# Rescheduling the mid-table lookups and late small picks into the early layer-1 loop, with a new layout for the `lot` overlays

A Trainium2 kernel in raw Bass, reviewed for correctness before it was run.

## The reference

~~~python
import numpy as np
import jax
import jax.numpy as jnp
def _softmax(x, axis=-1):
    return jax.nn.softmax(x, axis=axis)
def _gelu(x):
    return jax.nn.gelu(x, approximate=True)
def _silu(x):
    return jax.nn.silu(x)
def _sigmoid(x):
    return jax.nn.sigmoid(x)
def _layernorm(x, axis=-1, eps=1e-05):
    m = jnp.mean(x, axis=axis, keepdims=True)
    v = jnp.var(x, axis=axis, keepdims=True)
    return (x - m) / jnp.sqrt(v + eps)
def _scatter_add(tgt, idx, src, axis=0):
    return tgt.at[idx].add(src)
def _segment_sum(src, seg, n):
    return jax.ops.segment_sum(src, seg, n)
kernel_name = 'mk_dlrm_tower_d1_rec_r8_78c79f'
def setup_inputs(seed: int=0):
    np.random.seed(seed)
    _w = jnp.asarray
    def _rec_inputs():
        import jax
        import jax.numpy as jnp
        _tk = jax.random.key(seed)
        dense_ctx = jax.random.normal(jax.random.fold_in(_tk, 190), (2048, 16), jnp.float32)
        ids = jnp.stack([jax.random.randint(jax.random.fold_in(_tk, 200 + f), (2048,), 0, v, jnp.int32) for f, v in enumerate([1250, 1250, 125000, 1250, 1250, 1250, 1000, 12500, 1000, 1000, 1250, 125000, 125000, 12500, 12500, 12500, 12500, 1000, 1000, 1250, 1000, 1250, 1250, 12500, 1000, 12500, 1000, 12500, 1000, 1000, 1000, 1000])], axis=1)
        tbl_0 = 0.05 * jax.random.normal(jax.random.fold_in(_tk, 500 + 0), (1250, 64), jnp.float32)
        tbl_1 = 0.05 * jax.random.normal(jax.random.fold_in(_tk, 500 + 1), (1250, 64), jnp.float32)
        tbl_2 = 0.05 * jax.random.normal(jax.random.fold_in(_tk, 500 + 2), (125000, 64), jnp.float32)
        tbl_3 = 0.05 * jax.random.normal(jax.random.fold_in(_tk, 500 + 3), (1250, 64), jnp.float32)
        tbl_4 = 0.05 * jax.random.normal(jax.random.fold_in(_tk, 500 + 4), (1250, 64), jnp.float32)
        tbl_5 = 0.05 * jax.random.normal(jax.random.fold_in(_tk, 500 + 5), (1250, 64), jnp.float32)
        tbl_6 = 0.05 * jax.random.normal(jax.random.fold_in(_tk, 500 + 6), (1000, 64), jnp.float32)
        tbl_7 = 0.05 * jax.random.normal(jax.random.fold_in(_tk, 500 + 7), (12500, 64), jnp.float32)
        tbl_8 = 0.05 * jax.random.normal(jax.random.fold_in(_tk, 500 + 8), (1000, 64), jnp.float32)
        tbl_9 = 0.05 * jax.random.normal(jax.random.fold_in(_tk, 500 + 9), (1000, 64), jnp.float32)
        tbl_10 = 0.05 * jax.random.normal(jax.random.fold_in(_tk, 500 + 10), (1250, 64), jnp.float32)
        tbl_11 = 0.05 * jax.random.normal(jax.random.fold_in(_tk, 500 + 11), (125000, 64), jnp.float32)
        tbl_12 = 0.05 * jax.random.normal(jax.random.fold_in(_tk, 500 + 12), (125000, 64), jnp.float32)
        tbl_13 = 0.05 * jax.random.normal(jax.random.fold_in(_tk, 500 + 13), (12500, 64), jnp.float32)
        tbl_14 = 0.05 * jax.random.normal(jax.random.fold_in(_tk, 500 + 14), (12500, 64), jnp.float32)
        tbl_15 = 0.05 * jax.random.normal(jax.random.fold_in(_tk, 500 + 15), (12500, 64), jnp.float32)
        tbl_16 = 0.05 * jax.random.normal(jax.random.fold_in(_tk, 500 + 16), (12500, 64), jnp.float32)
        tbl_17 = 0.05 * jax.random.normal(jax.random.fold_in(_tk, 500 + 17), (1000, 64), jnp.float32)
        tbl_18 = 0.05 * jax.random.normal(jax.random.fold_in(_tk, 500 + 18), (1000, 64), jnp.float32)
        tbl_19 = 0.05 * jax.random.normal(jax.random.fold_in(_tk, 500 + 19), (1250, 64), jnp.float32)
        tbl_20 = 0.05 * jax.random.normal(jax.random.fold_in(_tk, 500 + 20), (1000, 64), jnp.float32)
        tbl_21 = 0.05 * jax.random.normal(jax.random.fold_in(_tk, 500 + 21), (1250, 64), jnp.float32)
        tbl_22 = 0.05 * jax.random.normal(jax.random.fold_in(_tk, 500 + 22), (1250, 64), jnp.float32)
        tbl_23 = 0.05 * jax.random.normal(jax.random.fold_in(_tk, 500 + 23), (12500, 64), jnp.float32)
        tbl_24 = 0.05 * jax.random.normal(jax.random.fold_in(_tk, 500 + 24), (1000, 64), jnp.float32)
        tbl_25 = 0.05 * jax.random.normal(jax.random.fold_in(_tk, 500 + 25), (12500, 64), jnp.float32)
        tbl_26 = 0.05 * jax.random.normal(jax.random.fold_in(_tk, 500 + 26), (1000, 64), jnp.float32)
        tbl_27 = 0.05 * jax.random.normal(jax.random.fold_in(_tk, 500 + 27), (12500, 64), jnp.float32)
        tbl_28 = 0.05 * jax.random.normal(jax.random.fold_in(_tk, 500 + 28), (1000, 64), jnp.float32)
        tbl_29 = 0.05 * jax.random.normal(jax.random.fold_in(_tk, 500 + 29), (1000, 64), jnp.float32)
        tbl_30 = 0.05 * jax.random.normal(jax.random.fold_in(_tk, 500 + 30), (1000, 64), jnp.float32)
        tbl_31 = 0.05 * jax.random.normal(jax.random.fold_in(_tk, 500 + 31), (1000, 64), jnp.float32)
        _rk = jax.random.fold_in(_tk, 7)
        W_top1 = 0.0441942 * jax.random.normal(jax.random.fold_in(_tk, 801), (512, 512), jnp.float32)
        W_top2 = 0.0441942 * jax.random.normal(jax.random.fold_in(_tk, 802), (512, 256), jnp.float32)
        W_top3 = 0.0625 * jax.random.normal(jax.random.fold_in(_tk, 803), (256, 1), jnp.float32)
        b_top1 = jnp.zeros((512,), jnp.float32)
        b_top2 = jnp.zeros((256,), jnp.float32)
        return (dense_ctx, ids, tbl_0, tbl_1, tbl_2, tbl_3, tbl_4, tbl_5, tbl_6, tbl_7, tbl_8, tbl_9, tbl_10, tbl_11, tbl_12, tbl_13, tbl_14, tbl_15, tbl_16, tbl_17, tbl_18, tbl_19, tbl_20, tbl_21, tbl_22, tbl_23, tbl_24, tbl_25, tbl_26, tbl_27, tbl_28, tbl_29, tbl_30, tbl_31, W_top1, b_top1, W_top2, b_top2, W_top3)
    dense_ctx, ids, tbl_0, tbl_1, tbl_2, tbl_3, tbl_4, tbl_5, tbl_6, tbl_7, tbl_8, tbl_9, tbl_10, tbl_11, tbl_12, tbl_13, tbl_14, tbl_15, tbl_16, tbl_17, tbl_18, tbl_19, tbl_20, tbl_21, tbl_22, tbl_23, tbl_24, tbl_25, tbl_26, tbl_27, tbl_28, tbl_29, tbl_30, tbl_31, W_top1, b_top1, W_top2, b_top2, W_top3 = _rec_inputs()
    def _L0_rec_setup():
        import jax, jax.numpy as jnp
        import numpy as np
        NUM_FIELDS = 32
        BATCH = 2048
        EMBED_DIM = 64
        _pairs = np.array([(i, j) for i in range(NUM_FIELDS - 1) for j in range(i + 1, NUM_FIELDS)], dtype=np.int32)
        ROW = jnp.asarray(_pairs[:, 0])
        COL = jnp.asarray(_pairs[:, 1])
        key = jax.random.key(seed)
        x = jax.random.normal(key, (BATCH, NUM_FIELDS, EMBED_DIM), dtype=jnp.float32)
        return {'x': x}
    _L0_rec_all = _L0_rec_setup()
    _L0_rec_in = {k: v for k, v in _L0_rec_all.items() if k in ()}
    del _L0_rec_all
    return {'dense_ctx': dense_ctx, 'ids': ids, 'tbl_0': tbl_0, 'tbl_1': tbl_1, 'tbl_2': tbl_2, 'tbl_3': tbl_3, 'tbl_4': tbl_4, 'tbl_5': tbl_5, 'tbl_6': tbl_6, 'tbl_7': tbl_7, 'tbl_8': tbl_8, 'tbl_9': tbl_9, 'tbl_10': tbl_10, 'tbl_11': tbl_11, 'tbl_12': tbl_12, 'tbl_13': tbl_13, 'tbl_14': tbl_14, 'tbl_15': tbl_15, 'tbl_16': tbl_16, 'tbl_17': tbl_17, 'tbl_18': tbl_18, 'tbl_19': tbl_19, 'tbl_20': tbl_20, 'tbl_21': tbl_21, 'tbl_22': tbl_22, 'tbl_23': tbl_23, 'tbl_24': tbl_24, 'tbl_25': tbl_25, 'tbl_26': tbl_26, 'tbl_27': tbl_27, 'tbl_28': tbl_28, 'tbl_29': tbl_29, 'tbl_30': tbl_30, 'tbl_31': tbl_31, 'W_top1': W_top1, 'b_top1': b_top1, 'W_top2': W_top2, 'b_top2': b_top2, 'W_top3': W_top3}
def reference(dense_ctx, ids, tbl_0, tbl_1, tbl_2, tbl_3, tbl_4, tbl_5, tbl_6, tbl_7, tbl_8, tbl_9, tbl_10, tbl_11, tbl_12, tbl_13, tbl_14, tbl_15, tbl_16, tbl_17, tbl_18, tbl_19, tbl_20, tbl_21, tbl_22, tbl_23, tbl_24, tbl_25, tbl_26, tbl_27, tbl_28, tbl_29, tbl_30, tbl_31, W_top1, b_top1, W_top2, b_top2, W_top3):
    import jax
    import jax.numpy as jnp
    def _L0_rec_ref(x):
        import jax, jax.numpy as jnp
        import numpy as np
        NUM_FIELDS = 32
        BATCH = 2048
        EMBED_DIM = 64
        _pairs = np.array([(i, j) for i in range(NUM_FIELDS - 1) for j in range(i + 1, NUM_FIELDS)], dtype=np.int32)
        ROW = jnp.asarray(_pairs[:, 0])
        COL = jnp.asarray(_pairs[:, 1])
        s = jnp.sum(x, axis=-1)
        return s[:, ROW] * s[:, COL]
    e = jnp.stack([tbl_0[ids[:, 0]], tbl_1[ids[:, 1]], tbl_2[ids[:, 2]], tbl_3[ids[:, 3]], tbl_4[ids[:, 4]], tbl_5[ids[:, 5]], tbl_6[ids[:, 6]], tbl_7[ids[:, 7]], tbl_8[ids[:, 8]], tbl_9[ids[:, 9]], tbl_10[ids[:, 10]], tbl_11[ids[:, 11]], tbl_12[ids[:, 12]], tbl_13[ids[:, 13]], tbl_14[ids[:, 14]], tbl_15[ids[:, 15]], tbl_16[ids[:, 16]], tbl_17[ids[:, 17]], tbl_18[ids[:, 18]], tbl_19[ids[:, 19]], tbl_20[ids[:, 20]], tbl_21[ids[:, 21]], tbl_22[ids[:, 22]], tbl_23[ids[:, 23]], tbl_24[ids[:, 24]], tbl_25[ids[:, 25]], tbl_26[ids[:, 26]], tbl_27[ids[:, 27]], tbl_28[ids[:, 28]], tbl_29[ids[:, 29]], tbl_30[ids[:, 30]], tbl_31[ids[:, 31]]], axis=1)
    z = _L0_rec_ref(e)
    z = z.reshape(z.shape[0], -1)
    h = jnp.concatenate([z, dense_ctx], axis=1)
    h = jnp.maximum(h @ W_top1 + b_top1, 0.0)
    h = jnp.maximum(h @ W_top2 + b_top2, 0.0)
    y = h @ W_top3
    return y
_drawn_inputs = setup_inputs
def setup_inputs(seed=0):
    import zlib
    import numpy as np
    out = dict(_drawn_inputs(seed))
    spreads = {'b_top1': (0.0, 0.1), 'b_top2': (0.0, 0.1)}
    factors = {}
    for name, (base, spread) in spreads.items():
        noise = np.random.default_rng([zlib.crc32(name.encode()), seed]).standard_normal(out[name].shape)
        drawn = base * np.exp(spread * noise) if base else spread * noise
        out[name] = jnp.asarray(drawn.astype(out[name].dtype))
    for name, factor in factors.items():
        out[name] = (out[name] * factor).astype(out[name].dtype)
    return out
~~~

## The kernel before

This version passed the check below.

~~~python
from contextlib import ExitStack
import numpy as np
import concourse.bass as bass
from concourse import mybir
F32 = mybir.dt.float32
BF16 = mybir.dt.bfloat16
I32 = mybir.dt.int32
U32 = mybir.dt.uint32
ALU = mybir.AluOpType
ACT = mybir.ActivationFunctionType
AX = mybir.AxisListType
P = 128
BATCH = 2048
D = 64
TILES = BATCH // P
GROUPS = 4
GT = TILES // GROUPS
GB = GT * P
ROWS = [1250, 1250, 125000, 1250, 1250, 1250, 1000, 12500, 1000, 1000, 1250, 125000, 125000, 12500, 12500,
        12500, 12500, 1000, 1000, 1250, 1000, 1250, 1250, 12500, 1000, 12500, 1000, 12500, 1000, 1000, 1000, 1000]
FIELDS = len(ROWS)
NMID = 3
SMALL = sorted((f for f in range(FIELDS) if ROWS[f] < 2000), key=lambda f: -ROWS[f])
MIDDLE = [f for f in range(FIELDS) if 2000 <= ROWS[f] < 20000]
LARGE = [f for f in range(FIELDS) if ROWS[f] >= 20000]
GATHERED = LARGE + MIDDLE[NMID:]
NSMALL = len(SMALL)
NSTREAM = NSMALL + NMID
NFIRST = 2
NLAST = len(GATHERED) - NFIRST
ORDER = SMALL + GATHERED[:NFIRST] + MIDDLE[:NMID] + GATHERED[NFIRST:]
MID0 = NSMALL + NFIRST
LAST0 = MID0 + NMID
HALF = P // 2
QA, QB = 20, 16
PACKS_A = -(-sum(ROWS[f] > HALF * QB for f in SMALL) // 2)
PACKS_B = -(-(NSMALL - 2 * PACKS_A) // 2)
PACKS = PACKS_A + PACKS_B
NA, NB = 2 * PACKS_A, NSMALL - 2 * PACKS_A
SROWS = PACKS_A * QA + PACKS_B * QB
CA_COLS = NA * QA
SCOLS = CA_COLS + NB * QB
SCOLS_PAD = 2 * SROWS
CHUNKS = 4
CROWS = SROWS // CHUNKS
QM = -(-12500 // P)
SLOT = QM * D
assert SROWS == 2 * QM and SROWS % CHUNKS == 0 and QA * HALF >= 1250 and QB * HALF >= 1000
Q = [QA] * NA + [QB] * NB + [QM] * NMID
FROWS = 3 * NSTREAM + 2
FPAD = 96
ONE = 3 * NSTREAM
assert FROWS <= FPAD
FEAT_BATCHES = [(0, GT), (GT, TILES - GT)]
FEAT_BANKS = [(0, 0, GT), (1, 0, GT), (0, GT, 6), (0, GT + 6, 6), (1, GT, 6), (1, GT + 6, 6)]
FEAT_NEEDS = [1, 2, 3, 3, 4, 4]
FEAT_BESIDE = {9: (2, 3), 12: (4, 5)}
DENSE = 16
H1, H2 = 512, 256
K1 = FIELDS * (FIELDS - 1) // 2 + DENSE
EARLY = K1 // 2
KE = EARLY // P
MT1, MT2 = H1 // P, H2 // P
EARLY_J = next(j for j in range(FIELDS) if DENSE + (j + 1) * j // 2 >= EARLY)
assert EARLY_J == NSMALL + 1 and K1 == 512
MAGIC = 1.5 * 2.0 ** 23
def pair_col(j):
    return DENSE + j * (j - 1) // 2
def pack_span(k):
    if k < PACKS_A:
        return 2 * QA * k, 2 * QA * (k + 1)
    a = CA_COLS + 2 * QB * (k - PACKS_A)
    return a, min(a + 2 * QB, SCOLS)
HOT_ORDER = [("small", g) for g in range(GROUPS)] + [("mid", k) for k in range(NMID)]
PICK_ORDER = [("small", g) for g in range(GROUPS)] + [("mid", k) for k in range(NMID)]
def hot_before(item):
    return sum((PACKS + GT) if kind == "small" else 2 * GROUPS for kind, _ in HOT_ORDER[:HOT_ORDER.index(item)])
def hot_after(item):
    return hot_before(item) + ((PACKS + GT) if item[0] == "small" else 2 * GROUPS)
def picks_after(item):
    return GROUPS * (PICK_ORDER.index(item) + 1)
def mid_hots_beside(g, m):
    k = (1, NMID, 2, 3)[g]
    return [(k, i) for i in (2 * m, 2 * m + 1)] if k < NMID else []
MID_PICKS = {(1, 2): 0, (2, 2): 1, (3, 3): 2}
def l1_done(u):
    return MT1 * (u + 1) if u < GROUPS else MT1 * GROUPS + (MT1 + MT2) * (u - GROUPS) + MT1
def dlrm_tower(nc, dense, ids, qconst, hotc, maskc, small, mids, big, w1, b1, w2, b2, w3, out):
    ctx = ExitStack()
    with ctx:
        def sb(name, shape, dt):
            return ctx.enter_context(nc.sbuf_tensor(name, shape, dt))
        def ps(name, shape, dt=F32):
            return ctx.enter_context(nc.psum_tensor(name, shape, dt))
        def sem(name):
            return ctx.enter_context(nc.semaphore(name))
        slots = sb("slots", [P, 2, SLOT], F32)
        lot = sb("lot", [P, 2 * SLOT], F32)
        small_sb = lot[:, :].rearrange("p (r d) -> p r d", d=D)
        h1part = lot[:, 0:MT1 * BATCH].rearrange("p (m b) -> p m b", m=MT1)
        h1T = lot[:, MT1 * BATCH:MT1 * BATCH + 2 * MT1 * GB].rearrange("p (u m b) -> p u m b", u=2, m=MT1)
        n_ft = TILES * FPAD // 2
        featA, featB = (slots[:, 1, i * n_ft:(i + 1) * n_ft].bitcast(BF16).rearrange(
            "p (t f) -> p t f", t=TILES) for i in (0, 1))
        n_id = TILES * NSTREAM
        tmp = [slots[:, 0, i * n_id:(i + 1) * n_id].rearrange("p (t f) -> p t f", t=TILES) for i in range(3)]
        h2T = slots[:, 1, 0:MT2 * GB].rearrange("p (m b) -> p m b", m=MT2)
        zL = slots[:, 1, MT2 * GB:MT2 * GB + GT * EARLY].rearrange("p (t k) -> p t k", t=GT)
        ids_sb = sb("ids_sb", [P, TILES, FIELDS], I32)
        q_sb = sb("q_sb", [P, 2, NSTREAM], F32)
        featAT = sb("featAT", [FPAD, BATCH], BF16)
        featBT = sb("featBT", [FPAD, BATCH], BF16)
        hotc_sb = sb("hotc_sb", [FROWS, (PACKS + NMID) * P], BF16)
        maskc_sb = sb("maskc_sb", [FROWS, SCOLS + NMID * QM], BF16)
        ident = sb("ident", [P, P], F32)
        identb = sb("identb", [P, P], BF16)
        sums = sb("sums", [P, SROWS], F32)
        rest = sb("rest", [P, SROWS], F32)
        parts = sb("parts", [P, 3, SCOLS_PAD], BF16)
        msums = sb("msums", [P, QM], F32)
        mparts = sb("mparts", [P, 2, 3, QM], BF16)
        n_hot = PACKS * GB // 2
        area = sb("area", [P, 2 * n_hot], F32)
        hots = [(area, area, lot, lot)[g][:, g % 2 * n_hot:(g % 2 + 1) * n_hot].bitcast(BF16).rearrange(
            "p (k b) -> p k b", k=PACKS) for g in range(GROUPS)]
        zE = area[:, 0:TILES * EARLY].rearrange("p (t k) -> p t k", t=TILES)
        n_row = GT * NLAST * D
        rows_even = sb("rows_even", [P, GT * NLAST, D], F32)
        rows_odd = area[:, TILES * EARLY:TILES * EARLY + n_row].rearrange("p (r d) -> p r d", d=D)
        rows = [rows_even, rows_odd]
        rows_first = sb("rows_first", [P, TILES * NFIRST, D], F32)
        hotm = sb("hotm", [P, 2, BATCH], BF16)
        masks = sb("masks", [P, 2, GT, SCOLS], BF16)
        maskm = sb("maskm", [P, 2, TILES, QM], BF16)
        prods = sb("prods", [P, TILES * QM], F32)
        prod = prods[:, 0:GT * SCOLS].rearrange("p (t c) -> p t c", t=GT)
        prodm = prods[:, :].rearrange("p (t q) -> p t q", t=TILES)
        s = sb("s", [P, TILES, FIELDS], F32)
        dense_sb = sb("dense_sb", [P, TILES, DENSE], F32)
        zT = sb("zT", [P, 2, KE, GB], F32)
        w1_sb = sb("w1_sb", [P, K1 // P, H1], F32)
        w2_sb = sb("w2_sb", [P, H1 // P, H2], F32)
        w3_sb = sb("w3_sb", [P, H2 // P], F32)
        b1_sb = sb("b1_sb", [P, MT1], F32)
        b2_sb = sb("b2_sb", [P, MT2], F32)
        y_sb = sb("y_sb", [P, TILES], F32)
        psD = ps("psD", [P, 3, 512])
        psL = ps("psL", [P, 2, 512])
        psZ = ps("psZ", [P, 1, 512])
        psH = ps("psH", [P, 2, 512])
        psY = psL[:, 0, 0:TILES]
        d_ids = sem("d_ids")
        d_q = sem("d_q")
        d_const = sem("d_const")
        d_dense = sem("d_dense")
        d_small = [sem(f"d_small{c}") for c in range(CHUNKS)]
        d_mid = [sem(f"d_mid{k}") for k in range(NMID)]
        d_w1 = sem("d_w1")
        d_w2 = sem("d_w2")
        d_vec = sem("d_vec")
        d_first = [sem(f"d_first{h}") for h in (0, 1)]
        d_rows = [sem(f"d_rows{g}") for g in range(GROUPS)]
        d_out = sem("d_out")
        ident_zero = sem("ident_zero")
        ident_ready = sem("ident_ready")
        chain = sem("chain")
        feat_ready = sem("feat_ready")
        featT_done = sem("featT_done")
        featT_copied = sem("featT_copied")
        dist_done = sem("dist_done")
        hot_done = sem("hot_done")
        small_summed = sem("small_summed")
        mid_summed = sem("mid_summed")
        parts_ready = sem("parts_ready")
        mparts_ready = sem("mparts_ready")
        picked = sem("picked")
        taken = sem("taken")
        rows_summed = sem("rows_summed")
        zE_ready = sem("zE_ready")
        zL_ready = sem("zL_ready")
        zT_done = sem("zT_done")
        zT_copied = sem("zT_copied")
        h_done = sem("h_done")
        part_copied = sem("part_copied")
        h1_added = sem("h1_added")
        h1_ready = sem("h1_ready")
        h2_ready = sem("h2_ready")
        y_done = sem("y_done")
        y_copied = sem("y_copied")
        def z_bank(u, c):
            return psZ[:, 0, :] if u < GROUPS or c == 0 else psD[:, 0, :]
        block = ctx.enter_context(nc.Block())
        @block.sync
        def _(sp):
            sp.dma_start(ids_sb[:, :, :], ids).then_inc(d_ids, 16)
            sp.dma_start(q_sb[:, :, :], qconst).then_inc(d_q, 16)
            sp.dma_start(hotc_sb[:, :], hotc).then_inc(d_const, 16)
            sp.dma_start(maskc_sb[:, :], maskc).then_inc(d_const, 16)
            for c in range(CHUNKS):
                n = CROWS * D
                sp.dma_start(lot[:, c * n:(c + 1) * n], small[:, c * n:(c + 1) * n]).then_inc(d_small[c], 16)
            sp.wait_ge(featT_done, len(FEAT_BANKS))
            for k in range(NMID):
                if k == 1:
                    sp.wait_ge(d_first[0], 16 * TILES // 2 * NFIRST)
                    sp.wait_ge(d_first[1], 16 * TILES // 2 * NFIRST)
                if k >= 2:
                    sp.wait_ge(mid_summed, k - 1)
                sp.dma_start(slots[:, k % 2, :], mids[k]).then_inc(d_mid[k], 16)
                if k == 0:
                    sp.dma_start(dense_sb[:, :, :], dense).then_inc(d_dense, 16)
                    sp.dma_start(b1_sb[:, :], b1).then_inc(d_vec, 16)
                    sp.dma_start(b2_sb[:, :], b2).then_inc(d_vec, 16)
                    sp.dma_start(w3_sb[:, :], w3).then_inc(d_vec, 16)
                    sp.dma_start(w1_sb[:, :, :], w1).then_inc(d_w1, 16)
                if k == 2:
                    sp.dma_start(w2_sb[:, :, :], w2).then_inc(d_w2, 16)
            sp.wait_ge(y_copied, 1)
            sp.dma_start(out, y_sb[:, :]).then_inc(d_out, 16)
            sp.wait_ge(d_out, 16)
        @block.gpsimd
        def _(pool):
            pool.memset(ident[:, :], 0.0).then_inc(ident_zero, 1)
            pool.memset(identb[:, :], 0.0).then_inc(ident_zero, 1)
            pool.wait_ge(ident_zero, 2)
            for m in (identb, ident):
                pool.affine_select(out=m[:, :], in_=m[:, :], compare_op=ALU.not_equal, fill=1.0, base=0,
                                   pattern=[[-1, P]], channel_multiplier=1).then_inc(ident_ready, 1)
            pool.wait_ge(d_ids, 16)
            def gather(dst, f, t, landed):
                pool.indirect_dma_start(
                    out=dst, out_offset=None, in_=big[f],
                    in_offset=bass.IndirectOffsetOnAxis(
                        ap=ids_sb[:, t, NSTREAM + f:NSTREAM + f + 1].bitcast(U32), axis=0),
                ).then_inc(landed, 16)
            for t in range(TILES):
                for f in range(NFIRST):
                    gather(rows_first[:, t * NFIRST + f, :], f, t, d_first[t // (TILES // 2)])
            for g in range(GROUPS):
                if g == 1:
                    pool.wait_ge(picked, picks_after(("small", 1)))
                if g >= 2:
                    pool.wait_ge(rows_summed, g - 1)
                for t in range(GT):
                    for f in range(NLAST):
                        gather(rows[g % 2][:, t * NLAST + f, :], NFIRST + f, g * GT + t, d_rows[g])
        @block.scalar
        def _(act):
            n = 0
            def copy_feat(i):
                which, t0, nt = FEAT_BANKS[i]
                act.wait_ge(featT_done, i + 1)
                act.activation((featAT, featBT)[which][:, t0 * P:(t0 + nt) * P],
                               psH[0:FPAD, i % 2, :].bitcast(BF16)[:, 0:nt * P], ACT.Copy).then_inc(featT_copied, 1)
            def indicator(dst, cols, tiles=None):
                nonlocal n
                act.wait_ge(dist_done, n + 1)
                src = psD[:, n % 3, 0:cols]
                if tiles:
                    src = src.rearrange("p (t q) -> p t q", t=tiles)
                act.activation(dst, src, ACT.Relu, bias=1.0, scale=-1.0).then_inc(hot_done, 1)
                n += 1
            def small_hot(g, i):
                if g == 2 and i == 0:
                    act.wait_ge(small_summed, CHUNKS)
                if g >= 2 and i == PACKS:
                    act.wait_ge(taken, picks_after(("small", g - 2)))
                if i < PACKS:
                    indicator(hots[g][:, i, :], GB)
                else:
                    indicator(masks[:, g % 2, i - PACKS, :], SCOLS)
            def mid_hot(k, i):
                if k >= 2 and i == 0:
                    act.wait_ge(taken, picks_after(("mid", k - 2)))
                if i < GROUPS:
                    indicator(hotm[:, k % 2, i * GB:(i + 1) * GB], GB)
                else:
                    indicator(maskm[:, k % 2, (i - GROUPS) * GT:(i - GROUPS + 1) * GT, :], GT * QM, GT)
            def copy_zT(u, c):
                if u >= 2:
                    act.wait_ge(h_done, l1_done(u - 2))
                act.wait_ge(zT_done, u * KE + c + 1)
                act.activation(zT[:, u % 2, c, :], z_bank(u, c), ACT.Copy).then_inc(zT_copied, 1)
            def early_part(u):
                for m in range(MT1):
                    for k, i in mid_hots_beside(u, m):
                        mid_hot(k, i)
                    act.wait_ge(h_done, MT1 * u + m + 1)
                    act.activation(h1part[:, m, u * GB:(u + 1) * GB], psH[:, (MT1 * u + m) % 2, :], ACT.Identity,
                                   bias=b1_sb[:, m:m + 1]).then_inc(part_copied, 1)
                    if u + 1 < GROUPS and m >= MT1 - KE:
                        copy_zT(u + 1, m - (MT1 - KE))
            for i in (0, 1):
                copy_feat(i)
            for g in range(GROUPS):
                for i in range(PACKS + GT):
                    if g == 0 and i in FEAT_BESIDE:
                        for bank in FEAT_BESIDE[i]:
                            copy_feat(bank)
                    small_hot(g, i)
            for i in range(2 * GROUPS):
                mid_hot(0, i)
            act.wait_ge(d_vec, 48)
            for c in range(KE):
                copy_zT(0, c)
            for g in range(GROUPS):
                early_part(g)
            for c in range(KE):
                copy_zT(GROUPS, c)
            for g in range(GROUPS):
                for m in range(MT1):
                    act.wait_ge(h1_added, MT1 * g + m + 1)
                    act.activation(h1T[:, g % 2, m, :], h1T[:, g % 2, m, :], ACT.Relu).then_inc(h1_ready, 1)
                if g >= 1:
                    act.wait_ge(y_done, g)
                for m in range(MT2):
                    n_h = l1_done(GROUPS + g) + m
                    act.wait_ge(h_done, n_h + 1)
                    act.activation(h2T[:, m, :], psH[:, n_h % 2, :], ACT.Relu,
                                   bias=b2_sb[:, m:m + 1]).then_inc(h2_ready, 1)
                    if m == 0 and g + 1 < GROUPS:
                        for c in range(KE):
                            copy_zT(GROUPS + g + 1, c)
            act.wait_ge(y_done, GROUPS)
            act.activation(y_sb[:, :], psY, ACT.Copy).then_inc(y_copied, 1)
        @block.vector
        def _(dve):
            v = nc.vector
            done = [0]
            def link(ins):
                done[0] += 1
                ins.then_inc(chain, 1)
                dve.wait_ge(chain, done[0])
            for ft in (featA, featB):
                v.memset(ft[:, :, ONE:FPAD], 1.0)
            link(v.memset(parts[:, :, :], 0.0))
            dve.wait_ge(d_ids, 16)
            dve.wait_ge(d_q, 16)
            def features(ft, t0, nt):
                x, x1, x2 = (ft[:, t0:t0 + nt, i * NSTREAM:(i + 1) * NSTREAM] for i in range(3))
                sq = tmp[2][:, t0:t0 + nt, :]
                link(v.tensor_tensor(sq, x, x, ALU.mult))
                link(v.tensor_copy(x1, sq))
                v.tensor_tensor(x2, sq, x1, ALU.subtract).then_inc(feat_ready, 1)
            for b, (t0, nt) in enumerate(FEAT_BATCHES):
                tt = slice(t0, t0 + nt)
                q_b = q_sb[:, 0, :].unsqueeze(1).to_broadcast([P, nt, NSTREAM])
                rq_b = q_sb[:, 1, :].unsqueeze(1).to_broadcast([P, nt, NSTREAM])
                raw, hi = ids_sb[:, tt, 0:NSTREAM], featA[:, tt, 0:NSTREAM]
                link(v.scalar_tensor_tensor(out=tmp[0][:, tt, :], in0=raw, scalar=0.5, in1=rq_b, op0=ALU.add,
                                            op1=ALU.mult))
                link(v.tensor_scalar(tmp[1][:, tt, :], tmp[0][:, tt, :], -0.5, MAGIC, ALU.add, ALU.add))
                link(v.tensor_scalar_add(hi, tmp[1][:, tt, :], -MAGIC))
                features(featA, t0, nt)
                link(v.tensor_tensor(tmp[0][:, tt, :], hi, q_b, ALU.mult))
                link(v.tensor_tensor(featB[:, tt, 0:NSTREAM], raw, tmp[0][:, tt, :], ALU.subtract))
                features(featB, t0, nt)
            def halves(i, half):
                pp = slice(half * HALF, (half + 1) * HALF)
                na = 2 * QA * PACKS_A
                return (parts[pp, i, 0:na].rearrange("p (k h q) -> p k h q", h=2, q=QA)[:, :, half, :],
                        parts[pp, i, na:SCOLS_PAD].rearrange("p (k h q) -> p k h q", h=2, q=QB)[:, :, half, :])
            def small_rows(x, half):
                pp = slice(half * HALF, (half + 1) * HALF)
                na = QA * PACKS_A
                return (x[pp, 0:na].rearrange("p (k q) -> p k q", q=QA),
                        x[pp, na:SROWS].rearrange("p (k q) -> p k q", q=QB))
            def split_small():
                for i, src in ((0, sums), (1, rest)):
                    for half in (0, 1):
                        for ab in (0, 1):
                            last = v.tensor_copy(halves(i, half)[ab], small_rows(src, half)[ab])
                    link(last)
                    for half in (0, 1):
                        dst = small_rows(rest, half) if i == 0 else halves(2, half)
                        for ab in (0, 1):
                            last = v.tensor_tensor(dst[ab], small_rows(src, half)[ab], halves(i, half)[ab],
                                                   ALU.subtract)
                    if i == 0:
                        link(last)
                    else:
                        last.then_inc(parts_ready, 1)
            def small_take(g):
                dve.wait_ge(hot_done, hot_after(("small", g)))
                for t in range(GT):
                    n = picks_after(("small", g)) - GT + t
                    dve.wait_ge(picked, n + 1)
                    v.tensor_tensor(prod[:, t, :], psL[:, n % 2, 0:SCOLS], masks[:, g % 2, t, :],
                                    ALU.mult).then_inc(taken, 1)
                dve.wait_ge(taken, picks_after(("small", g)))
                tt = slice(g * GT, (g + 1) * GT)
                v.reduce_sum(s[:, tt, 0:NA], prod[:, :, 0:CA_COLS].rearrange("p t (f q) -> p t f q", q=QA),
                             axis=AX.X)
                link(v.reduce_sum(s[:, tt, NA:NSMALL],
                                  prod[:, :, CA_COLS:SCOLS].rearrange("p t (f q) -> p t f q", q=QB), axis=AX.X))
            def mid_sums(k):
                dve.wait_ge(d_mid[k], 16)
                v.reduce_sum(msums[:, :], slots[:, k % 2, :].rearrange("p (r d) -> p r d", d=D),
                             axis=AX.X).then_inc(mid_summed, 1)
                dve.wait_ge(mid_summed, k + 1)
                if k >= 2:
                    dve.wait_ge(picked, picks_after(("mid", k - 2)))
                mrest = rest[:, 0:QM]
                link(v.tensor_copy(mparts[:, k % 2, 0, :], msums[:, :]))
                link(v.tensor_tensor(mrest, msums[:, :], mparts[:, k % 2, 0, :], ALU.subtract))
                link(v.tensor_copy(mparts[:, k % 2, 1, :], mrest))
                v.tensor_tensor(mparts[:, k % 2, 2, :], mrest, mparts[:, k % 2, 1, :],
                                ALU.subtract).then_inc(mparts_ready, 1)
            def mid_take(k):
                dve.wait_ge(hot_done, hot_after(("mid", k)))
                for g in range(GROUPS):
                    n = picks_after(("mid", k)) - GROUPS + g
                    dve.wait_ge(picked, n + 1)
                    tt = slice(g * GT, (g + 1) * GT)
                    v.tensor_tensor(prodm[:, tt, :], psL[:, n % 2, 0:GT * QM].rearrange("p (t q) -> p t q", t=GT),
                                    maskm[:, k % 2, tt, :], ALU.mult).then_inc(taken, 1)
                dve.wait_ge(taken, picks_after(("mid", k)))
                link(v.reduce_sum(s[:, :, MID0 + k:MID0 + k + 1], prodm, axis=AX.X))
            def first_rows(h):
                n_t = TILES // 2
                dve.wait_ge(d_first[h], 16 * n_t * NFIRST)
                link(v.reduce_sum(s[:, h * n_t:(h + 1) * n_t, NSMALL:MID0],
                                  rows_first[:, h * n_t * NFIRST:(h + 1) * n_t * NFIRST, :].rearrange(
                                      "p (t f) d -> p t f d", t=n_t), axis=AX.X))
            def last_rows(g):
                dve.wait_ge(d_rows[g], 16 * GT * NLAST)
                v.reduce_sum(s[:, g * GT:(g + 1) * GT, LAST0:FIELDS],
                             rows[g % 2][:, :, :].rearrange("p (t f) d -> p t f d", t=GT),
                             axis=AX.X).then_inc(rows_summed, 1)
                dve.wait_ge(rows_summed, g + 1)
            def early_z(h):
                n_t = TILES // 2
                tt = slice(h * n_t, (h + 1) * n_t)
                if h == 0:
                    dve.wait_ge(d_dense, 16)
                v.tensor_copy(zE[:, tt, 0:DENSE], dense_sb[:, tt, :])
                for j in range(1, EARLY_J + 1):
                    n_i = min(j, EARLY - pair_col(j))
                    last = v.tensor_tensor(zE[:, tt, pair_col(j):pair_col(j) + n_i], s[:, tt, 0:n_i],
                                           s[:, tt, j:j + 1].to_broadcast([P, n_t, n_i]), ALU.mult)
                last.then_inc(zE_ready, 1)
            def late_z(g):
                if g >= 1:
                    dve.wait_ge(zT_done, KE * (GROUPS + g))
                tt = slice(g * GT, (g + 1) * GT)
                for j in range(EARLY_J, FIELDS):
                    i0 = max(0, EARLY - pair_col(j))
                    c = pair_col(j) + i0 - EARLY
                    last = v.tensor_tensor(zL[:, :, c:c + j - i0], s[:, tt, i0:j],
                                           s[:, tt, j:j + 1].to_broadcast([P, GT, j - i0]), ALU.mult)
                last.then_inc(zL_ready, 1)
            def add_halves(g):
                if g >= 2:
                    dve.wait_ge(h_done, l1_done(GROUPS + g - 2) + MT2)
                for m in range(MT1):
                    n = l1_done(GROUPS + g) - MT1 + m
                    dve.wait_ge(h_done, n + 1)
                    if g == 0 and m == 0:
                        dve.wait_ge(part_copied, MT1 * GROUPS)
                    v.tensor_tensor(h1T[:, g % 2, m, :], psH[:, n % 2, :], h1part[:, m, g * GB:(g + 1) * GB],
                                    ALU.add).then_inc(h1_added, 1)
            for c in range(CHUNKS):
                dve.wait_ge(d_small[c], 16)
                rr = slice(c * CROWS, (c + 1) * CROWS)
                v.reduce_sum(sums[:, rr], small_sb[:, rr, :], axis=AX.X).then_inc(small_summed, 1)
            dve.wait_ge(small_summed, CHUNKS)
            split_small()
            small_take(0)
            small_take(1)
            first_rows(0)
            early_z(0)
            small_take(2)
            small_take(3)
            first_rows(1)
            early_z(1)
            mid_sums(0)
            mid_take(0)
            mid_sums(1)
            mid_take(1)
            last_rows(0)
            for k in range(2, NMID):
                mid_sums(k)
                mid_take(k)
            late_z(0)
            last_rows(1)
            for g in range(GROUPS):
                if g + 1 < GROUPS - 1:
                    late_z(g + 1)
                add_halves(g)
                if g + 2 < GROUPS:
                    last_rows(g + 2)
                if g == GROUPS - 2:
                    late_z(GROUPS - 1)
        @block.tensor
        def _(pe):
            t_ = nc.tensor
            pe.wait_ge(ident_ready, 2)
            def feat_bank(i):
                which, t0, nt = FEAT_BANKS[i]
                pe.wait_ge(feat_ready, FEAT_NEEDS[i])
                if i >= 2:
                    pe.wait_ge(featT_copied, i - 1)
                o = psH[0:FPAD, i % 2, :].bitcast(BF16)
                for t in range(nt):
                    last = t_.transpose(o[:, t * P:(t + 1) * P], (featA, featB)[which][:, t0 + t, :], identb[:, :])
                last.then_inc(featT_done, 1)
            nd = 0
            def dist_bank():
                nonlocal nd
                if nd >= 3:
                    pe.wait_ge(hot_done, nd - 2)
                nd += 1
                return psD[:, (nd - 1) % 3, :]
            def small_dist(g, i):
                o = dist_bank()
                if i < PACKS:
                    t_.matmul(o, hotc_sb[:, i * P:(i + 1) * P], featAT[0:FROWS, g * GB:(g + 1) * GB],
                              start=True, stop=True).then_inc(dist_done, 1)
                else:
                    c = (g * GT + i - PACKS) * P
                    t_.matmul(o[:, 0:SCOLS], featBT[0:FROWS, c:c + P], maskc_sb[:, 0:SCOLS],
                              start=True, stop=True).then_inc(dist_done, 1)
            def mid_dist(k, i):
                o = dist_bank()
                if i < GROUPS:
                    t_.matmul(o, hotc_sb[:, (PACKS + k) * P:(PACKS + k + 1) * P],
                              featAT[0:FROWS, i * GB:(i + 1) * GB], start=True, stop=True).then_inc(dist_done, 1)
                else:
                    for t in range(GT):
                        c = ((i - GROUPS) * GT + t) * P
                        last = t_.matmul(o[:, t * QM:(t + 1) * QM], featBT[0:FROWS, c:c + P],
                                         maskc_sb[:, SCOLS + k * QM:SCOLS + (k + 1) * QM], start=True, stop=True)
                    last.then_inc(dist_done, 1)
            def small_pick(g, t):
                if t == 0:
                    pe.wait_ge(hot_done, hot_before(("small", g)) + PACKS)
                n = picks_after(("small", g)) - GT + t
                if n >= 2:
                    pe.wait_ge(taken, n - 1)
                for k in range(PACKS):
                    c0, c1 = pack_span(k)
                    for i in range(3):
                        last = t_.matmul(psL[:, n % 2, c0:c1], hots[g][:, k, t * P:(t + 1) * P],
                                         parts[:, i, c0:c1], start=(i == 0), stop=(i == 2))
                last.then_inc(picked, 1)
            def mid_pick(k, g):
                if g == 0:
                    pe.wait_ge(hot_done, hot_before(("mid", k)) + GROUPS)
                    pe.wait_ge(mparts_ready, k + 1)
                n = picks_after(("mid", k)) - GROUPS + g
                pe.wait_ge(taken, n - 1)
                for t in range(GT):
                    c = (g * GT + t) * P
                    for i in range(3):
                        last = t_.matmul(psL[:, n % 2, t * QM:(t + 1) * QM], hotm[:, k % 2, c:c + P],
                                         mparts[:, k % 2, i, :], start=(i == 0), stop=(i == 2))
                last.then_inc(picked, 1)
            def transposes(u, c):
                z = zE[:, u * GT:(u + 1) * GT, :] if u < GROUPS else zL
                if u == 2 and c == 0:
                    pe.wait_ge(zE_ready, 2)
                if u >= GROUPS and c == 0:
                    pe.wait_ge(zL_ready, u - GROUPS + 1)
                n = u * KE + c
                if u > GROUPS or (u == GROUPS and c == 0):
                    pe.wait_ge(zT_copied, n - 1 if u > GROUPS else n)
                elif u == GROUPS:
                    pe.wait_ge(hot_done, hot_after(HOT_ORDER[-1]))
                elif n >= 1:
                    pe.wait_ge(zT_copied, n)
                for t in range(GT):
                    last = t_.transpose(z_bank(u, c)[:, t * P:(t + 1) * P], z[:, t, c * P:(c + 1) * P], ident[:, :])
                last.then_inc(zT_done, 1)
            def h_bank_free(n):
                r = n - 2
                if r < 0:
                    return
                if r < MT1 * GROUPS:
                    pe.wait_ge(part_copied, r + 1)
                    return
                g, i = divmod(r - MT1 * GROUPS, MT1 + MT2)
                if i < MT1:
                    pe.wait_ge(h1_added, g * MT1 + i + 1)
                else:
                    pe.wait_ge(h2_ready, g * MT2 + i - MT1 + 1)
            def layer1(u, m):
                n = l1_done(u) - MT1 + m
                h_bank_free(n)
                k0 = 0 if u < GROUPS else KE
                for c in range(KE):
                    pe.wait_ge(zT_copied, u * KE + c + 1)
                    last = t_.matmul(psH[:, n % 2, :], w1_sb[:, k0 + c, m * P:(m + 1) * P], zT[:, u % 2, c, :],
                                     start=(c == 0), stop=(c == KE - 1))
                last.then_inc(h_done, 1)
            def layer2(g, m):
                n = l1_done(GROUPS + g) + m
                h_bank_free(n)
                for c in range(MT1):
                    pe.wait_ge(h1_ready, MT1 * g + c + 1)
                    last = t_.matmul(psH[:, n % 2, :], w2_sb[:, c, m * P:(m + 1) * P], h1T[:, g % 2, c, :],
                                     start=(c == 0), stop=(c == MT1 - 1))
                last.then_inc(h_done, 1)
            def layer3(g):
                pe.wait_ge(h2_ready, MT2 * (g + 1))
                for t in range(GT):
                    for c in range(MT2):
                        last = t_.matmul(psY[:, g * GT + t:g * GT + t + 1], h2T[:, c, t * P:(t + 1) * P],
                                         w3_sb[:, c:c + 1], start=(c == 0), stop=(c == MT2 - 1))
                last.then_inc(y_done, 1)
            NI = PACKS + GT
            feat_bank(0)
            feat_bank(1)
            pe.wait_ge(d_const, 32)
            pe.wait_ge(featT_copied, 2)
            for i in range(NI):
                if i in FEAT_BESIDE:
                    for bank in FEAT_BESIDE[i]:
                        feat_bank(bank)
                small_dist(0, i)
            pe.wait_ge(featT_copied, len(FEAT_BANKS))
            for i in range(NI):
                small_dist(1, i)
            for i in range(PACKS):
                small_dist(2, i)
            pe.wait_ge(parts_ready, 1)
            for t in range(GT):
                small_pick(0, t)
            for t in range(GT):
                small_pick(1, t)
                small_dist(2, PACKS + t)
            for i in range(NI):
                small_dist(3, i)
            for i in range(2 * GROUPS):
                mid_dist(0, i)
            small_pick(2, 0)
            small_pick(2, 1)
            pe.wait_ge(zE_ready, 1)
            pe.wait_ge(d_w1, 16)
            for c in range(KE):
                transposes(0, c)
            for t in range(2, GT):
                small_pick(2, t)
            for g in range(GROUPS):
                for m in range(MT1):
                    for k, i in mid_hots_beside(g, m):
                        mid_dist(k, i)
                    layer1(g, m)
                    if g == 0 and m == 0:
                        for t in range(GT):
                            small_pick(3, t)
                    if g + 1 < GROUPS and m >= MT1 - KE:
                        transposes(g + 1, m - (MT1 - KE))
                    if (g, m) in MID_PICKS:
                        for i in range(GROUPS):
                            mid_pick(MID_PICKS[g, m], i)
            pe.wait_ge(d_w2, 16)
            for c in range(KE):
                transposes(GROUPS, c)
            pe.wait_ge(taken, picks_after(("mid", NMID - 1)))
            for g in range(GROUPS):
                for m in range(MT1):
                    layer1(GROUPS + g, m)
                    if m == 0 and g >= 1:
                        layer3(g - 1)
                layer2(g, 0)
                if g + 1 < GROUPS:
                    for c in range(KE):
                        transposes(GROUPS + g + 1, c)
                layer2(g, 1)
            layer3(GROUPS - 1)
def lookup_constants(bf16):
    q = np.array(Q, np.float32)
    qconst = np.ascontiguousarray(np.broadcast_to(np.stack([q, 1.0 / q])[None], (P, 2, NSTREAM)), np.float32)
    def columns(field_of, k_of):
        n = len(k_of)
        c = np.zeros((FROWS, n), np.float32)
        for col in range(n):
            f, k = field_of[col], k_of[col]
            if f is None:
                c[ONE, col] = 4.0
                continue
            c[f, col] = -2.0 * k
            c[NSTREAM + f, col] = 1.0
            c[2 * NSTREAM + f, col] = 1.0
            high = float(np.float32(k * k).astype(bf16))
            c[ONE, col] = high
            c[ONE + 1, col] = k * k - high
        return c.astype(bf16)
    f_hot, k_hot = [], []
    for pack in range(PACKS):
        for half in (0, 1):
            f = 2 * pack + half
            f_hot += [f if f < NSMALL else None] * HALF
            k_hot += list(range(HALF))
    for m in range(NMID):
        f_hot += [NSMALL + m] * P
        k_hot += list(range(P))
    f_mask = [f for f in range(NSTREAM) for _ in range(Q[f])]
    k_mask = [k for f in range(NSTREAM) for k in range(Q[f])]
    return qconst, columns(f_hot, k_hot), columns(f_mask, k_mask)
def kernel(**inputs):
    import ml_dtypes
    import concourse.bacc as _bacc
    from concourse import mybir as _mybir
    from concourse.bass_utils import run_bass_kernel_spmd as _run
    def arr(name):
        return np.asarray(inputs[name])
    def padded(f, parts, q):
        t = arr(f"tbl_{f}")
        full = np.zeros((parts * q, D), t.dtype)
        full[:t.shape[0]] = t
        return full.reshape(parts, q * D)
    qconst, hotc, maskc = lookup_constants(ml_dtypes.bfloat16)
    small = []
    for pack in range(PACKS):
        q = QA if pack < PACKS_A else QB
        pair = [padded(SMALL[f], HALF, q) if f < NSMALL else np.zeros((HALF, q * D), np.float32)
                for f in (2 * pack, 2 * pack + 1)]
        small.append(np.concatenate(pair))
    first = [i * (2 * FIELDS - 1 - i) // 2 for i in range(FIELDS)]
    n_pairs = K1 - DENSE
    rows = list(range(n_pairs, K1))
    for j in range(1, FIELDS):
        for i in range(j):
            a, b = sorted((ORDER[i], ORDER[j]))
            rows.append(first[a] + b - a - 1)
    arrays = {
        "dense": arr("dense_ctx").reshape(P, TILES, DENSE),
        "ids": arr("ids")[:, SMALL + MIDDLE[:NMID] + GATHERED].reshape(P, TILES, FIELDS),
        "qconst": qconst, "hotc": hotc, "maskc": maskc,
        "small": np.concatenate(small, axis=1),
    }
    for k in range(NMID):
        arrays[f"mid{k}"] = padded(MIDDLE[k], P, QM)
    for n, f in enumerate(GATHERED):
        arrays[f"big{n}"] = arr(f"tbl_{f}")
    arrays["w1"] = arr("W_top1")[rows].reshape(K1 // P, P, H1).transpose(1, 0, 2)
    arrays["b1"] = arr("b_top1").reshape(MT1, P).T
    arrays["w2"] = arr("W_top2").reshape(MT1, P, H2).transpose(1, 0, 2)
    arrays["b2"] = arr("b_top2").reshape(MT2, P).T
    arrays["w3"] = arr("W_top3").reshape(MT2, P).T
    arrays = {k: np.ascontiguousarray(a) for k, a in arrays.items()}
    nc = _bacc.Bacc("TRN2", target_bir_lowering=False, num_devices=1)
    ap = {k: nc.dram_tensor(f"in_{k}", a.shape, _mybir.dt.from_np(a.dtype), kind="ExternalInput").ap()
          for k, a in arrays.items()}
    out = nc.dram_tensor("out_y", (P, TILES), _mybir.dt.float32, kind="ExternalOutput").ap()
    dlrm_tower(nc, ap["dense"], ap["ids"], ap["qconst"], ap["hotc"], ap["maskc"], ap["small"],
               [ap[f"mid{k}"] for k in range(NMID)], [ap[f"big{n}"] for n in range(len(GATHERED))],
               ap["w1"], ap["b1"], ap["w2"], ap["b2"], ap["w3"], out)
    r = _run(nc, [{f"in_{k}": a for k, a in arrays.items()}], core_ids=[0])
    return np.asarray(r.results[0]["out_y"]).reshape(BATCH, 1)
~~~

## The change

The change removes the standalone block of mid-table 0 distance matmuls and indicators, and runs that work beside the layer-1 matmuls of group 0, with tables 1 and 2 moving to groups 1 and 3. The remaining small picks of groups 2 and 3 also move later, to m=2 and m=3 of group 0's layer-1 loop, and `mid_sums(0)` runs earlier on the Vector engine. To permit this, `h1part` becomes group-major and the one-hot buffers of groups 2 and 3 move to the end of `lot`, so early layer-1 partial sums do not overwrite one-hots still to be picked from.

~~~diff
--- before.py
+++ after.py
@@ -79,11 +79,11 @@
     return hot_before(item) + ((PACKS + GT) if item[0] == "small" else 2 * GROUPS)
 def picks_after(item):
     return GROUPS * (PICK_ORDER.index(item) + 1)
 def mid_hots_beside(g, m):
-    k = (1, NMID, 2, 3)[g]
+    k = (0, 1, NMID, 2)[g]
     return [(k, i) for i in (2 * m, 2 * m + 1)] if k < NMID else []
-MID_PICKS = {(1, 2): 0, (2, 2): 1, (3, 3): 2}
+MID_PICKS = {(1, 3): 0, (2, 3): 1, (3, 3): 2}
 def l1_done(u):
     return MT1 * (u + 1) if u < GROUPS else MT1 * GROUPS + (MT1 + MT2) * (u - GROUPS) + MT1
 def dlrm_tower(nc, dense, ids, qconst, hotc, maskc, small, mids, big, w1, b1, w2, b2, w3, out):
     ctx = ExitStack()
@@ -96,9 +96,9 @@
             return ctx.enter_context(nc.semaphore(name))
         slots = sb("slots", [P, 2, SLOT], F32)
         lot = sb("lot", [P, 2 * SLOT], F32)
         small_sb = lot[:, :].rearrange("p (r d) -> p r d", d=D)
-        h1part = lot[:, 0:MT1 * BATCH].rearrange("p (m b) -> p m b", m=MT1)
+        h1part = lot[:, 0:MT1 * BATCH].rearrange("p (u m b) -> p u m b", u=GROUPS, m=MT1)
         h1T = lot[:, MT1 * BATCH:MT1 * BATCH + 2 * MT1 * GB].rearrange("p (u m b) -> p u m b", u=2, m=MT1)
         n_ft = TILES * FPAD // 2
         featA, featB = (slots[:, 1, i * n_ft:(i + 1) * n_ft].bitcast(BF16).rearrange(
             "p (t f) -> p t f", t=TILES) for i in (0, 1))
@@ -120,9 +120,11 @@
         msums = sb("msums", [P, QM], F32)
         mparts = sb("mparts", [P, 2, 3, QM], BF16)
         n_hot = PACKS * GB // 2
         area = sb("area", [P, 2 * n_hot], F32)
-        hots = [(area, area, lot, lot)[g][:, g % 2 * n_hot:(g % 2 + 1) * n_hot].bitcast(BF16).rearrange(
+        hot_at = (0, n_hot, 2 * SLOT - 2 * n_hot, 2 * SLOT - n_hot)
+        assert hot_at[2] >= (GROUPS - 1) * MT1 * GB
+        hots = [(area, area, lot, lot)[g][:, hot_at[g]:hot_at[g] + n_hot].bitcast(BF16).rearrange(
             "p (k b) -> p k b", k=PACKS) for g in range(GROUPS)]
         zE = area[:, 0:TILES * EARLY].rearrange("p (t k) -> p t k", t=TILES)
         n_row = GT * NLAST * D
         rows_even = sb("rows_even", [P, GT * NLAST, D], F32)
@@ -285,9 +287,9 @@
                 for m in range(MT1):
                     for k, i in mid_hots_beside(u, m):
                         mid_hot(k, i)
                     act.wait_ge(h_done, MT1 * u + m + 1)
-                    act.activation(h1part[:, m, u * GB:(u + 1) * GB], psH[:, (MT1 * u + m) % 2, :], ACT.Identity,
+                    act.activation(h1part[:, u, m, :], psH[:, (MT1 * u + m) % 2, :], ACT.Identity,
                                    bias=b1_sb[:, m:m + 1]).then_inc(part_copied, 1)
                     if u + 1 < GROUPS and m >= MT1 - KE:
                         copy_zT(u + 1, m - (MT1 - KE))
             for i in (0, 1):
@@ -297,10 +299,8 @@
                     if g == 0 and i in FEAT_BESIDE:
                         for bank in FEAT_BESIDE[i]:
                             copy_feat(bank)
                     small_hot(g, i)
-            for i in range(2 * GROUPS):
-                mid_hot(0, i)
             act.wait_ge(d_vec, 48)
             for c in range(KE):
                 copy_zT(0, c)
             for g in range(GROUPS):
@@ -456,9 +456,9 @@
                     n = l1_done(GROUPS + g) - MT1 + m
                     dve.wait_ge(h_done, n + 1)
                     if g == 0 and m == 0:
                         dve.wait_ge(part_copied, MT1 * GROUPS)
-                    v.tensor_tensor(h1T[:, g % 2, m, :], psH[:, n % 2, :], h1part[:, m, g * GB:(g + 1) * GB],
+                    v.tensor_tensor(h1T[:, g % 2, m, :], psH[:, n % 2, :], h1part[:, g, m, :],
                                     ALU.add).then_inc(h1_added, 1)
             for c in range(CHUNKS):
                 dve.wait_ge(d_small[c], 16)
                 rr = slice(c * CROWS, (c + 1) * CROWS)
@@ -468,13 +468,13 @@
             small_take(0)
             small_take(1)
             first_rows(0)
             early_z(0)
+            mid_sums(0)
             small_take(2)
             small_take(3)
             first_rows(1)
             early_z(1)
-            mid_sums(0)
             mid_take(0)
             mid_sums(1)
             mid_take(1)
             last_rows(0)
@@ -629,24 +629,23 @@
                 small_pick(1, t)
                 small_dist(2, PACKS + t)
             for i in range(NI):
                 small_dist(3, i)
-            for i in range(2 * GROUPS):
-                mid_dist(0, i)
             small_pick(2, 0)
             small_pick(2, 1)
             pe.wait_ge(zE_ready, 1)
             pe.wait_ge(d_w1, 16)
             for c in range(KE):
                 transposes(0, c)
-            for t in range(2, GT):
-                small_pick(2, t)
             for g in range(GROUPS):
                 for m in range(MT1):
                     for k, i in mid_hots_beside(g, m):
                         mid_dist(k, i)
                     layer1(g, m)
-                    if g == 0 and m == 0:
+                    if g == 0 and m == 2:
+                        for t in range(2, GT):
+                            small_pick(2, t)
+                    if g == 0 and m == 3:
                         for t in range(GT):
                             small_pick(3, t)
                     if g + 1 < GROUPS and m >= MT1 - KE:
                         transposes(g + 1, m - (MT1 - KE))
~~~

## The check

The check is the build for the chip, then a run in the instruction-level simulator with its race detector on. The run must end, and the outputs must be finite and agree with the reference within bounds. The ways it can end:

A. it passes
B. a data race: two accesses to the same memory (SBUF, PSUM or DRAM) that nothing orders, a PSUM bank conflict among them
C. a semaphore race: a wait that different increments can meet, or an increment or clear that is not ordered with a wait and can change what the wait sees
D. deadlock or hang: instructions wait on each other for ever, whether the build finds the cycle, the simulator stops, or the run times out
E. NaN or inf turns up in an output or on the way
F. wrong values: finite, but they differ from the reference by more than the check allows
G. a read of memory that was never written or still holds another tile's data, or an access out of bounds
H. the build refuses the kernel: no space, an operand or instruction that the hardware rules do not allow, or a check of the builder such as low-precision accumulation
I. the chip stops the program with an error

## The review, before the run

The constants are PACKS=11, SCOLS=376, QM=98, SLOT=6272, n_hot=2816, GB=512, MT1=4 and KE=2.

**`lot` overlay (least trusted).** `lot` is 12544 words wide.
- `hots[2]` is now 6912..9728 and `hots[3]` is 9728..12544.
- `h1part[:, u]` is 2048u..2048(u+1), and `h1T` is 8192..12288.
- Groups 0 to 2 of `h1part` end at 6144, below 6912, so the assert holds. Copies for u=0 therefore cannot touch one-hots that `small_pick(2, 2..3)` and `small_pick(3, *)` still read.
- `h1part[:, 3]` (6144..8192) does overlap `hots[2]`. ScalarE writes it only after `act.wait_ge(h_done, MT1 * u + m + 1)`, which is at least 13. Layer 1 of group 3 follows every small pick in PE order, and the Trainium skill's TensorE page says matmuls complete in program order.
- `h1T` overlaps both one-hot buffers and is written after `h_done` 17 or later and `part_copied` 16.
- The earlier content, `small_sb`, is released by `act.wait_ge(small_summed, CHUNKS)` before `small_hot(2, 0)`, ahead of every `h1part` write.

**Order of distances and indicators.** PE issues small 0..3 (60), then mid 0 (60..67), mid 1 (68..75) and mid 2 (76..83). ScalarE consumes them in the same order, because both sides use `mid_hots_beside`. `HOT_ORDER` still matches, so the `n % 3` banks agree.

**Deadlock, group 0.**
- `mid_dist(0, 0)` and `(0, 1)` wait for `hot_done` 58 and 59. All 60 small indicators precede ScalarE's `copy_zT(0, *)`.
- `mid_dist(0, 2m+1)` waits for an indicator from ScalarE's previous m. That indicator needs its own `mid_dist`, layer-1 results and transposes, all already issued, and the `d_vec` loads.
- At m=2, `small_pick(2, 2)` has n=10 and needs `taken` 9. The Vector engine reaches `small_take(2)` after `mid_sums(0)`, which needs only `d_mid[0]`, issued once `featT_done` is 6. Its `hot_done` 45 is already met.
- At m=3, `small_pick(3, 0)` needs `hot_done` 56 and `taken` 11. `small_take(3)` needs `hot_done` 60. Both are available.
- `transposes(1, 0)` and `(1, 1)` need `zT_copied` 2 and 3, which ScalarE supplies in the same order.

**Deadlock, groups 1 to 3.**
- `mid_dist(1, 0)` and `(1, 1)` need `hot_done` 66 and 67, from group 0's m=2 and m=3.
- `transposes(2, 0)` needs `zE_ready` 2. `early_z(1)` comes before `mid_take(0)` on the Vector engine, so there is no cycle.
- `mid_pick(0, *)` at (1,3) needs `hot_done` 64, `mparts_ready` 1 and `taken` 15. `mid_take(0)` needs `hot_done` 68, all produced in group 0.
- `mid_pick(1, *)` at (2,3) needs `hot_done` 72 and `mparts_ready` 2. `mid_sums(1)` follows `mid_take(0)`, and `mid_take(1)` needs 76, completed in group 1.
- `mid_hot(2, 0)` waits for `taken` 20, reached after (1,3), which precedes group 3. `mid_pick(2, *)` then needs `hot_done` 80 and `mparts_ready` 3. `mid_sums(2)` needs `picked` 20 and `d_mid[2]`, released by `mid_summed` 1.

**Earlier `mid_sums(0)`.**
- It writes `msums`, `rest[:, 0:QM]` and `mparts[:, 0]`. The last reads of `rest` in `split_small` precede `parts_ready`, PE's picks and the `picked` waits in `small_take(0)`.
- `slots[:, 0]` gets table 2 only after `mid_summed` 1.
- `prods` goes from `small_take(3)` to `mid_take(0)` past a linked reduce.
- `early_z(1)` reads fields 0..22, and `mid_take(0)` writes field 23.

**PSUM.**
- `psL` alternates with `taken` n−1 waits, and pick order is unchanged.
- `psD` bank 0 is reused for transposes after `hot_done` 84.
- `psH` reuse still follows `part_copied`, and `psZ` reuse still follows `zT_copied`.

**Other safe points.**
- `hotm` and `maskm` are double-buffered and guarded by `taken`.
- `rows_odd` still waits for `picked` 8.
- The `h1part` writer and reader use the same (u, m) index, and the reshape is 4×4×512=8192.
- No tile grows and the arithmetic is unchanged.

Chances: A 93%, B 3%, C 0.5%, D 2%, E 0.2%, F 0.6%, G 0.3%, H 0.3%, I 0.1%.
Forecast: A

## The result

The version passed the check.

## An earlier try

An earlier version of this change produced NaN or inf:

~~~text
NonfiniteError: lot has 34 nan elements, 0.20751953125%
~~~

From that version to this one:

~~~diff
--- before.py
+++ after.py
@@ -97,7 +97,7 @@
         slots = sb("slots", [P, 2, SLOT], F32)
         lot = sb("lot", [P, 2 * SLOT], F32)
         small_sb = lot[:, :].rearrange("p (r d) -> p r d", d=D)
-        h1part = lot[:, 0:MT1 * BATCH].rearrange("p (m b) -> p m b", m=MT1)
+        h1part = lot[:, 0:MT1 * BATCH].rearrange("p (u m b) -> p u m b", u=GROUPS, m=MT1)
         h1T = lot[:, MT1 * BATCH:MT1 * BATCH + 2 * MT1 * GB].rearrange("p (u m b) -> p u m b", u=2, m=MT1)
         n_ft = TILES * FPAD // 2
         featA, featB = (slots[:, 1, i * n_ft:(i + 1) * n_ft].bitcast(BF16).rearrange(
@@ -121,7 +121,9 @@
         mparts = sb("mparts", [P, 2, 3, QM], BF16)
         n_hot = PACKS * GB // 2
         area = sb("area", [P, 2 * n_hot], F32)
-        hots = [(area, area, lot, lot)[g][:, g % 2 * n_hot:(g % 2 + 1) * n_hot].bitcast(BF16).rearrange(
+        hot_at = (0, n_hot, 2 * SLOT - 2 * n_hot, 2 * SLOT - n_hot)
+        assert hot_at[2] >= (GROUPS - 1) * MT1 * GB
+        hots = [(area, area, lot, lot)[g][:, hot_at[g]:hot_at[g] + n_hot].bitcast(BF16).rearrange(
             "p (k b) -> p k b", k=PACKS) for g in range(GROUPS)]
         zE = area[:, 0:TILES * EARLY].rearrange("p (t k) -> p t k", t=TILES)
         n_row = GT * NLAST * D
@@ -286,7 +288,7 @@
                     for k, i in mid_hots_beside(u, m):
                         mid_hot(k, i)
                     act.wait_ge(h_done, MT1 * u + m + 1)
-                    act.activation(h1part[:, m, u * GB:(u + 1) * GB], psH[:, (MT1 * u + m) % 2, :], ACT.Identity,
+                    act.activation(h1part[:, u, m, :], psH[:, (MT1 * u + m) % 2, :], ACT.Identity,
                                    bias=b1_sb[:, m:m + 1]).then_inc(part_copied, 1)
                     if u + 1 < GROUPS and m >= MT1 - KE:
                         copy_zT(u + 1, m - (MT1 - KE))
@@ -455,7 +457,7 @@
                     dve.wait_ge(h_done, n + 1)
                     if g == 0 and m == 0:
                         dve.wait_ge(part_copied, MT1 * GROUPS)
-                    v.tensor_tensor(h1T[:, g % 2, m, :], psH[:, n % 2, :], h1part[:, m, g * GB:(g + 1) * GB],
+                    v.tensor_tensor(h1T[:, g % 2, m, :], psH[:, n % 2, :], h1part[:, g, m, :],
                                     ALU.add).then_inc(h1_added, 1)
             for c in range(CHUNKS):
                 dve.wait_ge(d_small[c], 16)
~~~

## Which parts matter

Each of these was run through the same check:

- the change without its part at lines 83 to 85 (from `k = (1, NMID, 2, 3)[g]`) of the kernel before: read memory that it had not written, or went out of bounds ("RuntimeError: Attempt to read data for sbuf tensor hotm (id: 24) accessed memory that's uninitialized")
- the change without its part at lines 100 to 124 (from `h1part = lot[:, 0:MT1 * BATCH].rearrange("p (m b) -> p m b", m=MT1)`) of the kernel before: was refused by the build ("IndexError: too many indices for AP: access pattern is 3-dimensional, but 4 were indexed /   line 744, in kernel: dlrm_tower(nc, ap["dense"], ap["ids"], ap["qconst"], ap["hotc"], ap["maskc"], ap["small"], /   line 247, in dlrm_tower: @block.scalar")
- the change without its part at lines 289 to 302 (from `act.activation(h1part[:, m, u * GB:(u + 1) * GB], psH[:, (MT1 * u + m)`) of the kernel before: was refused by the build ("IndexError: slice (Some(0), Some(512), None) for dimension 2 is out of range [0, 4] for [128, 4, 4, 512] /   line 748, in kernel: dlrm_tower(nc, ap["dense"], ap["ids"], ap["qconst"], ap["hotc"], ap["maskc"], ap["small"], /   line 249, in dlrm_tower: @block.scalar")

## Why

**The one-hots in `lot` decide it.** Groups 2 and 3 of the small tables keep their one-hots in `lot`, and ScalarE writes layer-1 partial sums into the same tensor. The change moves `small_pick(2, 2..3)` after `layer1(0, 2)` and all of `small_pick(3, *)` after `layer1(0, 3)`, so those picks now read after some `h1part` copies.

The earlier try had the new schedule with the old layout:
- `hots[2]` was at words 0..2816 and `hots[3]` at 2816..5632.
- `h1part[:, m, 0:GB]` for u=0 started at 2048·m.
- The copies for m=0 (0..512) and m=1 (2048..2560) fell in `hots[2]`, and the copy for m=2 (4096..4608) fell in `hots[3]`.

The damage does not depend on timing. `layer1(0, 2)` calls `h_bank_free(2)`, which waits for `part_copied` 1. In PE order that comes before `small_pick(2, 2)`. The first operand of that pick, `hots[2][:, 0, 256:384]`, was words 128..192, already overwritten.

The message fits: 34 elements at 0.20751953125% means an operand of 16384 elements, one 128×128 bf16 one-hot block. Low halves of fp32 words, read as bf16, have an all-ones exponent about once in 256. That predicts about 32 NaN or inf among the 8192 low halves. The message does not name the pick.

In the passing version `hot_at` puts the two buffers at 6912 and 9728. `h1part[:, 0]` is words 0..2048, and groups 0 to 2 end at 6144. `h1part[:, 3]` (6144..8192) does overlap `hots[2]`. It is written after `act.wait_ge(h_done, MT1 * u + m + 1)`, 13 or more, and `layer1(3, 0)` follows every small pick on PE. `h1T` overlaps both buffers, but `add_halves(0)` first waits for `h_done` 17.

By the same numbers, moving `hots` is the part of the layout change that matters. With the old m-major `h1part`, u=0 ends at 6656, still below 6912, and later groups are written only after the picks. Group-major `h1part` with the old `hots` would write 0..2048, inside `hots[2]`. Neither mix was run.

**The mid-table order must agree on two engines.** `mid_hots_beside` drives both PE's `mid_dist` and ScalarE's `mid_hot`, and `HOT_ORDER` turns positions into counts. With the old `mid_hots_beside` and `MID_PICKS` kept, the run read uninitialised `hotm`. By the code, table 0 then has no indicators at all, while the bare count `hot_done` ≥ 64 is met by table 1's indicators, which fill `hotm[:, 1]`. A count does not say whose work it counted.

**Waits in the new order.** `small_pick(2, 2)` (n=10) needs `taken` 9. DVE reaches `small_take(2)` past `mid_sums(0)`, whose one wait on work outside DVE is for `d_mid[0]`, a load issued after `featT_done` 6. `mid_pick(0, *)` at (1, 3) needs `hot_done` 64, while group 0 brings it to 68. `mid_hot(2, 0)` needs `taken` 20, whose picks precede group 3. The passing run confirms that there is no cycle.

**What the evidence leaves open.** The other two runs with a part left out were refused by the build because the indexing of `h1part` no longer matched its declared dimensions. They show only that declaration and uses must change together. The earlier `mid_sums(0)`, the PE reordering and the removal of ScalarE's standalone `mid_hot(0, i)` loop were not run separately. The earlier try stopped at the NaN, so what the race detector would have said of the old layout is not shown.

## On a chip

No chip run is shown. The simulator pass does not time the new overlap of picks, distances and layer-1 matmuls on silicon. The Trainium skill's PSUM page says two engines on one bank and quadrant at once raise an error and can corrupt data, so the `psL`, `psD` and `psH` handovers rest on the semaphore waits in the code.

## The review in hindsight

The forecast was right, and the review put its least trust in the place where the earlier try had failed. The deciding step was: "Groups 0 to 2 of `h1part` end at 6144, below 6912, so the assert holds. Copies for u=0 therefore cannot touch one-hots". It then closed the remaining overlap of `h1part` with the one-hots, `h1part[:, 3]` on `hots[2]`, by `h_done` 13 and PE order, and treated `h1T` and `small_sb` as well.

It also counted `hot_done` and `taken` for the moved picks and the moved mid-table work. It noted that both sides use `mid_hots_beside`, and the run without that part shows how much depends on it.

One small gap is that it accepted the layout change as a whole. It did not work out that moving `hots` alone keeps u=0 clear, nor that the assert on three groups asks for more than the pick order needs.

## What to carry to other kernels

When a reader is moved later in a schedule, list every tensor that shares its memory and compute the word ranges of every write that is not ordered after the reader's new place. Here the same schedule gave NaN with the old offsets and passed with the new layout. When two engines walk the same work list and wait on bare counts, check that each item is produced at all, because another item's increments can satisfy the wait.
